# A change to a kernel

A Trainium2 kernel in Tile. Each change is traced through the code before it is run; then its result is given, and at the end why.

## The inputs

From the reference program:

~~~python
kernel_name = 'mk_sandwich_d2_jaxref_r8_b8f403'
~~~

The reference program's inputs, by name, type and shape:

~~~text
L0_attn_x: float32 [4, 1024, 128]
L0_attn_W_in: float32 [512, 128]
L0_attn_conv_w: float32 [256, 1, 3]
L0_attn_conv_b: float32 [256]
L0_attn_W_xproj: float32 [40, 256]
L0_attn_W_dt: float32 [256, 8]
L0_attn_b_dt: float32 [256]
L0_attn_A_log: float32 [256, 16]
L0_attn_D: float32 [256]
L0_attn_W_out: float32 [128, 256]
L0_ffn_gate_w: float32 [8, 128]
L0_ffn_W1: float32 [8, 128, 512]
L0_ffn_b1: float32 [8, 512]
L0_ffn_W2: float32 [8, 512, 128]
L0_ffn_b2: float32 [8, 128]
L0_ffn_sW1: float32 [128, 512]
L0_ffn_sb1: float32 [512]
L0_ffn_sW2: float32 [512, 128]
L0_ffn_sb2: float32 [128]
L1_attn_Wq: float32 [128, 512]
L1_attn_Wkv: float32 [128, 1024]
L1_attn_Wout: float32 [512, 128]
L1_attn_lambda_q1: float32 [32]
L1_attn_lambda_k1: float32 [32]
L1_attn_lambda_q2: float32 [32]
L1_attn_lambda_k2: float32 [32]
L1_attn_gamma: float32 [64]
L1_ffn_ln1_w: float32 [128]
L1_ffn_ln1_b: float32 [128]
L1_ffn_ln2_w: float32 [128]
L1_ffn_ln2_b: float32 [128]
L1_ffn_smha_sim: float32 [128, 8]
L1_ffn_smha_gates: float32 [8]
L1_ffn_q_proj: float32 [8, 128, 128]
L1_ffn_k_proj: float32 [8, 128, 128]
L1_ffn_v_proj: float32 [8, 128, 128]
L1_ffn_o_proj: float32 [8, 128, 128]
L1_ffn_moe_sim: float32 [128, 8]
L1_ffn_moe_gates: float32 [8]
L1_ffn_w1: float32 [8, 128, 128]
L1_ffn_w2: float32 [8, 128, 128]
~~~

## The kernel

This version passes the check below. Parts that the changes do not touch are left out, as marked.

~~~python
import math
from contextlib import ExitStack
import concourse.bass as bass
import concourse.tile as tile
from concourse import mybir
from concourse._compat import with_exitstack
from concourse.masks import make_causal_mask, make_identity
F32 = mybir.dt.float32
AF = mybir.ActivationFunctionType
ALU = mybir.AluOpType
AX = mybir.AxisListType
PSUM = bass.MemoryType.PSUM
DRAM = bass.MemoryType.DRAM
P = 128
B, T, C = 4, 1024, 128
NB = T // P
HALF = 512
# ... lines 18 to 20 left out
E, FF = 8, 512
NK = FF // P
H, HD = 8, 32
LAMBDA_INIT = 0.8 - 0.6 * math.exp(-0.3 * 1)
RMS_EPS = 1e-8
LAG = 3
QG = 2
V_CW, V_CB, V_BDT, V_D, V_A = 0, 3, 4, 5, 6
NV = V_A + NS
def bc(ap, shape):
    return ap.unsqueeze(len(shape) - 1).to_broadcast(shape)
@with_exitstack
def model_kernel(ctx: ExitStack, tc: tile.TileContext, a: dict, out: bass.AP):
    nc = tc.nc
    const = ctx.enter_context(tc.tile_pool(name="const", bufs=1))
    small = ctx.enter_context(tc.tile_pool(name="small", bufs=3))
    x_d = a["x"].rearrange("b (n p) c -> b p n c", p=P)
    out_d = out.rearrange("b (n p) c -> b p n c", p=P)
    xs = [const.tile([P, NB, C], F32, name=f"x{b}") for b in range(B)]
# ... lines 40 to 61 left out
    ident = const.tile([P, P], F32, name="ident")
    make_identity(nc, ident)
    eps = const.tile([P, 1], F32, name="eps")
    nc.vector.memset(eps, LN_EPS)
    before = const.tile([P, E, E], F32, name="before")
# ... lines 67 to 69 left out
    def ln_stats(src, n):
        st = small.tile([P, NB, 6], F32, name="ln_st")
        mv = small.tile([P, NB, 2], F32, name="ln_mv")
# ... lines 73 to 77 left out
        rs = small.tile([P, NB], F32, name="ln_rs")
        nc.vector.reciprocal(rs[:, 0:n], sd[:, 0:n])
        return mv, rs
    def layernorm(dst, src, n):
        mv, rs = ln_stats(src, n)
        for i in range(n):
            nc.vector.tensor_scalar(
                dst[:, i, :], src[:, i, :], mv[:, i, 0:1], rs[:, i : i + 1], ALU.subtract, ALU.mult
            )
    def add_layernorm(dst, src, n, pool):
        y = pool.tile([P, n, C], F32, name="ln_y")
        layernorm(y, src, n)
        nc.vector.tensor_tensor(dst, dst, y, ALU.add)
    def transpose_blocks(dst, src, n, pool, tag):
        for g in range(0, n, 4):
            ps = pool.tile([P, HALF], F32, name="tr_ps", tag=tag)
            m = min(4, n - g)
            for i in range(m):
                nc.tensor.transpose(ps[:, i * P : (i + 1) * P], src[:, g + i, :], ident)
            nc.scalar.copy(dst[:, g * P : (g + m) * P], ps[:, 0 : m * P])
# ... lines 98 to 122 left out
    f1 = tc.alloc_tile_pool(name="f1", bufs=1, side="right")
    f2 = tc.alloc_tile_pool(name="f2", bufs=2, side="right")
    with ExitStack() as ph:
        ps = ph.enter_context(tc.tile_pool(name="l0_ps", bufs=2, space=PSUM))
        ps_y = ph.enter_context(tc.tile_pool(name="m_psy", bufs=1, space=PSUM))
        ps_h = ph.enter_context(tc.tile_pool(name="f_psh", bufs=2, space=PSUM))
        ps_e = ph.enter_context(tc.tile_pool(name="f_pse", bufs=1, space=PSUM))
        ps_s = ph.enter_context(tc.tile_pool(name="m_pss", bufs=1, space=PSUM))
# ... lines 131 to 136 left out
        def mamba(p1, p2, p3):
            xnTs = {}
            def front(b, h):
                if h == 0:
                    xn = p1.tile([P, NB, C], F32, name="m_xn")
# ... lines 142 to 146 left out
                xnT, t0 = xnTs[b], h * HALF
                uc = p2.tile([P, 2, HALF], F32, name="m_uc")
                zs = p2.tile([P, 2, HALF], F32, name="m_zs")
                for j in range(2):
                    pp = ps.tile([P, HALF], F32, name="m_pp", tag="l0")
                    for k in range(3):
                        nc.tensor.matmul(
                            pp, w_u[:, k, j * P : (j + 1) * P], xnT[:, t0 + k : t0 + k + HALF], start=k == 0, stop=k == 2
                        )
                    pin(nc.scalar.activation(uc[:, j, :], pp, AF.Silu, bias=vec[:, j, V_CB : V_CB + 1]))
                for j in range(2):
                    pp = ps.tile([P, HALF], F32, name="m_pp", tag="l0")
                    nc.tensor.matmul(
                        pp, w_in[:, DE + j * P : DE + (j + 1) * P], xnT[:, t0 + 1 : t0 + 1 + HALF], start=True, stop=True
                    )
                    pin(nc.scalar.activation(zs[:, j, :], pp, AF.Silu))
                proj = p2.tile([NPROJ, HALF], F32, name="m_proj")
                pp = ps.tile([P, HALF], F32, name="m_pp", tag="l0")
                for j in range(2):
                    nc.tensor.matmul(pp[0:NPROJ, :], w_x[:, j, :], uc[:, j, :], start=j == 0, stop=j == 1)
                nc.scalar.copy(proj, pp[0:NPROJ, :])
                bc_d = dr.tile([NPROJ, HALF], F32, name="m_bcd")
                nc.sync.dma_start(bc_d, proj)
                delta = p2.tile([P, 2, HALF], F32, name="m_delta")
                du = p2.tile([P, 2, HALF], F32, name="m_du")
# ... lines 172 to 174 left out
                for j in range(2):
                    bdt = vec[:, j, V_BDT : V_BDT + 1]
                    pp = ps.tile([P, HALF], F32, name="m_pp", tag="l0")
                    nc.tensor.matmul(pp, w_dt[:, j * P : (j + 1) * P], proj[0:DTR, :], start=True, stop=True)
                    nc.scalar.activation(ex[:, j, :], pp, AF.Abs, bias=bdt)
                    nc.vector.tensor_scalar(delta[:, j, :], pp, bdt, 0.0, ALU.add, ALU.max)
                pin(nc.scalar.activation(ex, ex, AF.Exp, scale=-1.0))
                pin(nc.scalar.activation(lg, ex, AF.Ln, bias=1.0))
                nc.gpsimd.tensor_scalar(ro, ex, 1.0, -1.0, ALU.add, ALU.add)
                nc.gpsimd.tensor_tensor(ex, ex, ro, ALU.subtract)
                nc.vector.tensor_tensor(delta, delta, lg, ALU.add)
                nc.vector.tensor_tensor(delta, delta, ex, ALU.add)
                nc.vector.tensor_tensor(du, delta, uc, ALU.mult)
                return uc, zs, bc_d, delta, du
            ready = front(0, 0)
            yield 30
            for g in range(2 * B):
                b, h = g // 2, g % 2
                uc, zs, bc_d, delta, du = ready
                if h == 0:
                    state = p2.tile([P, 2, NS], F32, name="m_state")
                y_ps = [ps_y.tile([P, HALF], F32, name=f"m_y{j}") for j in range(2)]
                for n in range(NS):
# ... lines 198 to 201 left out
                    for j in range(2):
                        da = p3.tile([P, HALF], F32, name="m_da", bufs=6)
                        pin(nc.scalar.activation(da, delta[:, j, :], AF.Exp, scale=neg_a[:, j, n : n + 1]))
                        hb = p3.tile([P, HALF], F32, name="m_hb", bufs=6)
                        nc.gpsimd.tensor_tensor(hb, du[:, j, :], bt, ALU.mult)
                        hh = ps_s.tile([P, HALF], F32, name="m_hh")
                        nc.vector.tensor_tensor_scan(
                            hh, da, hb, 0.0 if h == 0 else state[:, j, n : n + 1], ALU.mult, ALU.add
                        )
                        if h == 0:
                            nc.vector.tensor_copy(state[:, j, n : n + 1], hh[:, HALF - 1 : HALF])
                        nc.vector.tensor_tensor(hb, hh, ct, ALU.mult)
                        nc.tensor.matmul(y_ps[j], ident, hb, start=n == 0, stop=n == NS - 1)
                    yield 5.2
                    if n == NS - 7 and g + 1 < 2 * B:
                        ready = front((g + 1) // 2, (g + 1) % 2)
                        yield 8
                y = uc
                for j in range(2):
                    nc.vector.scalar_tensor_tensor(
                        y[:, j, :], uc[:, j, :], vec[:, j, V_D : V_D + 1], y_ps[j], ALU.mult, ALU.add
                    )
                nc.vector.tensor_tensor(y, y, zs, ALU.mult)
                po = ps.tile([P, 4, C], F32, name="m_po", tag="l0")
                for i in range(4):
                    for j in range(2):
                        nc.tensor.matmul(po[:, i, :], y[:, j, i * P : (i + 1) * P], w_o[:, j, :], start=j == 0, stop=j == 1)
                add_layernorm(xs[b][:, h * 4 : h * 4 + 4, :], po, 4, small)
                yield None
        def experts(b, h):
            xh = xs[b][:, h * 4 : h * 4 + 4, :]
            xn = f2.tile([P, 4, C], F32, name="f_xn")
            layernorm(xn, xh, 4)
            xnT = f2.tile([P, HALF], F32, name="f_xnT")
            transpose_blocks(xnT, xn, 4, ps, "l0")
            lg = ps.tile([P, 4, E], F32, name="f_lg", tag="l0")
            for i in range(4):
                nc.tensor.matmul(lg[:, i, :], xnT[:, i * P : (i + 1) * P], gate_w, start=True, stop=True)
            mx = f1.tile([P, 4], F32, name="f_mx")
            nc.vector.tensor_reduce(mx, lg, AX.X, ALU.max)
            pr = f1.tile([P, 4, E], F32, name="f_pr")
            nc.vector.tensor_tensor(pr, lg, bc(mx, [P, 4, E]), ALU.subtract)
            pin(nc.scalar.activation(pr, pr, AF.Exp))
            s2 = f1.tile([P, 4, E], F32, name="f_s2")
            top2(s2, pr, 4, f1)
            nc.vector.tensor_tensor(pr, pr, s2, ALU.mult)
            comb = f1.tile([P, 4, E + 1], F32, name="f_comb")
            nc.vector.memset(comb[:, :, E : E + 1], 1.0)
            normalized(comb[:, :, 0:E], pr, 4, f1)
            combT = f2.tile([E + 1, HALF], F32, name="f_combT")
            tp = ps.tile([P, HALF], F32, name="f_ct", tag="l0")
            for i in range(4):
                nc.tensor.transpose(tp[0 : E + 1, i * P : (i + 1) * P], comb[:, i, :], ident)
            nc.scalar.copy(combT, tp[0 : E + 1, :])
            cb_d = dr.tile([E, HALF], F32, name="f_cbd")
            nc.sync.dma_start(cb_d, combT[0:E, :])
            yield 10
            def up(e):
                ht = f2.tile([P, NK, HALF], F32, name="f_ht")
                for k in range(NK):
                    hp = ps_h.tile([P, HALF], F32, name="f_hp")
                    nc.tensor.matmul(hp, w1[:, e, k * P : (k + 1) * P], xnT, start=True, stop=True)
                    i = e * NK + k
                    pin(nc.scalar.activation(ht[:, k, :], hp, AF.Gelu, bias=b1[:, i : i + 1]))
# ... lines 266 to 269 left out
            for i, e in enumerate(order):
                nxt = up(order[i + 1]) if e < E - 1 or e == E else None
                yp = ps_e.tile([P, HALF], F32, name="f_yp")
                if e == E:
                    nc.tensor.matmul(yp, b2, combT, start=True, stop=False)
                for k in range(NK):
                    nc.tensor.matmul(yp, w2[:, e, k, :], ht[:, k, :], start=k == 0 and e < E, stop=k == NK - 1)
                if e == E:
                    nc.scalar.copy(acc, yp)
                else:
                    cb = f2.tile([P, HALF], F32, name="f_cb")
                    nc.sync.dma_start(cb, cb_d[e, :].partition_broadcast(P))
                    nc.vector.tensor_tensor(cb, yp, cb, ALU.mult)
                    nc.gpsimd.tensor_tensor(acc, acc, cb, ALU.add)
                ht = nxt
                yield 10
            tp = ps.tile([P, 4, C], F32, name="f_tp", tag="l0")
            for i in range(4):
                nc.tensor.transpose(tp[:, i, :], acc[:, i * P : (i + 1) * P], ident)
            add_layernorm(xh, tp, 4, small)
        def side_by_side(m):
            ready, running, at_m, at_f = [], None, 0.0, 0.0
            while True:
                if running is None and ready:
                    running = experts(*ready.pop(0))
                    at_f = max(at_f, at_m)
                if running is not None and at_f <= at_m:
                    took = next(running, None)
                    if took is None:
                        running = None
                    else:
                        at_f += took
                    continue
                took = next(m, "end")
                if took == "end":
                    break
                if took is None:
                    ready.append(halves.pop(0))
                else:
                    at_m += took
            return running, ready
        halves = [(b, h) for b in range(B) for h in range(2)]
# ... lines 312 to 316 left out
        wb = ctx.enter_context(tc.tile_pool(name="wb", bufs=1, reuse_waits="tile"))
        w_q = load(wb, "w_q", [P, 2 * H * HD], a["w_q"], nc.sync)
        w_kv = load(wb, "w_kv", [P, 4 * H * HD], a["w_kv"], nc.sync)
        w_out = load(wb, "w_out", [P, 4, C], a["w_out"].rearrange("(k p) c -> p k c", p=P), nc.sync)
        lams = load(wb, "lams", [P, 4, HD], a["lams"].partition_broadcast(P).rearrange("p (k d) -> p k d", k=4), nc.sync)
        gam = load(wb, "gam", [P, 1], a["gam"].unsqueeze(1), nc.sync)
        lnw = load(wb, "lnw", [P, 4, C], a["lnw"].partition_broadcast(P).rearrange("p (k d) -> p k d", k=4), nc.sync)
        sims = load(wb, "sims", [P, 2 * E], a["sims"], nc.sync)
        gates = load(wb, "gates", [P, 2 * E], a["gates"].partition_broadcast(P), nc.sync)
        ew = {}
        for nm in ("q_proj", "k_proj", "v_proj", "o_proj", "e_w1", "e_w2"):
            ew[nm] = load(wb, nm, [P, E, P], a[nm].rearrange("e c h -> c e h"), nc.sync)
        for _ in running or ():
            pass
        for bh in ready:
            for _ in experts(*bh):
                pass
    f2.release()
    f1.release()
    wa.release()
    with ExitStack() as ph:
        p1 = ph.enter_context(tc.tile_pool(name="d1", bufs=1))
        p2 = ph.enter_context(tc.tile_pool(name="d2", bufs=2))
# ... lines 340 to 345 stand in the diff
        nc.vector.tensor_reduce(le, lm, AX.X, ALU.add)
        nc.scalar.activation(le, le, AF.Exp)
        nlam = p1.tile([P, 1], F32, name="d_nlam")
        nc.vector.tensor_tensor(nlam, le[:, 1:2], le[:, 0:1], ALU.subtract)
# ... lines 350 to 386 stand in the diff
                                g = slice((2 * s + c) * HD, (2 * s + c + 1) * HD)
                                if nm == "q":
# ... lines 389 to 517 stand in the diff
        ps = ph.enter_context(tc.tile_pool(name="r_ps", bufs=3, space=PSUM))
        ps_y = ph.enter_context(tc.tile_pool(name="r_psy", bufs=1, space=PSUM))
        ps_2 = ph.enter_context(tc.tile_pool(name="r_ps2", bufs=2, space=PSUM))
        causal = p1.tile([P, P], F32, name="causal")
        make_causal_mask(nc, causal, mask_val=-3.0e38)
        ones = p1.tile([P, P], F32, name="ones")
        nc.vector.memset(ones, 1.0)
        sq = p1.tile([P, 2 * E], F32, name="r_sq")
        nc.vector.tensor_tensor(sq, sims, sims, ALU.mult)
        cs = ps.tile([P, 2 * E], F32, name="r_cs", tag="rps")
        nc.tensor.matmul(cs, ones, sq, start=True, stop=True)
        nc.scalar.activation(sq, cs, AF.Sqrt)
        nc.vector.tensor_scalar_max(sq, sq, 1e-12)
        rq = p1.tile([P, 2 * E], F32, name="r_rq")
        nc.vector.reciprocal(rq, sq)
        simn = p1.tile([P, 2 * E], F32, name="r_simn")
        nc.vector.tensor_tensor(simn, sims, rq, ALU.mult)
        nc.scalar.activation(gates, gates, AF.Sigmoid)
        sel4 = p1.tile([P, E, P], F32, name="sel4")
        for g in range(4):
            rows = slice(g * 32, (g + 1) * 32)
            nc.vector.tensor_copy(sel4[rows, :, :], bc(ident[rows, g * 32 : g * 32 + E], [32, E, P]))
        def spread_rows(w, nm, bufs):
            wT = p1.tile([P, T], F32, name=nm, bufs=bufs)
            for g in range(2):
                tp = ps.tile([P, HALF], F32, name="r_tw", tag="rps")
                for i in range(4):
                    nc.tensor.transpose(tp[:, i * P : (i + 1) * P], w[:, g * 4 + i, :, :].rearrange("p a c -> p (a c)"), ident)
                nc.scalar.copy(wT[:, g * HALF : (g + 1) * HALF], tp)
            return wT
        def spread(wT, e, h):
            out = ps_2.tile([P, 2, HALF], F32, name="r_bp", tag="rps2")
            for j in range(2):
                g = (e % 4 + j) * 32
                nc.tensor.matmul(
                    out[:, j, :],
                    sel4[g : g + 32, e + j, :],
                    wT[g : g + 32, h * HALF : (h + 1) * HALF],
                    start=True,
                    stop=True,
                )
            return out
        def weighted(src, wT, h, nm):
            ts = [p1.tile([P, 4, HALF], F32, name=nm, bufs=2) for _ in range(2)]
            for e in range(0, E, 2):
                bp = spread(wT, e, h)
                nc.vector.tensor_tensor(
                    ts[e // 4][:, e % 4 : e % 4 + 2, :], bp, src.unsqueeze(1).to_broadcast([P, 2, HALF]), ALU.mult
                )
            return ts
        def affine(t, k):
            for o, op in ((0, ALU.mult), (1, ALU.add)):
                w = lnw[:, k + o, :].unsqueeze(1).to_broadcast([P, NB, C])
                nc.vector.tensor_tensor(t, t, w, op)
        def gating(rw, nT, n, k):
            sq = p2.tile([P, NB, C], F32, name="g_sq", tag="r_pt")
            nc.scalar.activation(sq, n, AF.Square)
            nn = p1.tile([P, NB], F32, name="g_nn")
            nc.vector.tensor_reduce(nn, sq, AX.X, ALU.add)
            nc.scalar.activation(nn, nn, AF.Sqrt)
            nc.vector.tensor_scalar_max(nn, nn, 1e-12)
            rn = p1.tile([P, NB], F32, name="g_rn")
            nc.vector.reciprocal(rn, nn)
            lp = ps.tile([P, NB, E], F32, name="g_lp", tag="rps")
# ... lines 582 to 584 left out
            nc.vector.tensor_tensor(l, lp, bc(rn, [P, NB, E]), ALU.mult)
            nc.vector.tensor_tensor(l, l, gates[:, k * E : (k + 1) * E].unsqueeze(1).to_broadcast([P, NB, E]), ALU.subtract)
# ... lines 587 to 604 left out
        def batch(b):
# ... lines 606 to 617 left out
            wT = spread_rows(rw, "r_wT", 2)
            yield 11
            qkv = {nm: p1.tile([P, T], F32, name=f"r_{nm}", bufs=1 if nm == "v_proj" else 2) for nm in ("q_proj", "k_proj", "v_proj")}
            for h in range(2):
                cols = slice(h * HALF, (h + 1) * HALF)
                ns = weighted(nT[:, cols], wT, h, "r_ns")
                yield 3
                for nm in ("q_proj", "k_proj", "v_proj"):
                    pp = ps.tile([P, HALF], F32, name="r_pp", tag="rps")
# ... lines 627 to 634 left out
            hs = xin
            se = p1.tile([P, NB], F32, name="r_se")
            ri = p1.tile([P, NB], F32, name="r_ri")
            for h in range(2):
                pT = p1.tile([P, NB, 4, P], F32, name="r_pT")
                for qb in range(h * 4, h * 4 + 4):
                    nk = (qb + 1) * P
                    sp = ps_2.tile([P, T], F32, name="r_sp", tag="rps2")
                    for c in range(0, nk, HALF):
                        cols = slice(c, min(c + HALF, nk))
                        nc.tensor.matmul(sp[:, cols], q[:, qb * P : nk], k[:, cols], start=True, stop=True)
                    nc.vector.tensor_tensor(sp[:, qb * P : nk], sp[:, qb * P : nk], causal, ALU.add)
                    m = small.tile([P, 1], F32, name="r_m")
                    nc.vector.tensor_reduce(m, sp[:, 0:nk], AX.X, ALU.max)
                    nc.vector.tensor_scalar_mul(m, m, -SC)
                    pt = p2.tile([P, T], F32, name="r_pt")
                    nc.scalar.activation(pt[:, 0:nk], sp[:, 0:nk], AF.Exp, bias=m, scale=SC, accum_out=se[:, qb : qb + 1])
                    tp = ps_2.tile([P, NB, P], F32, name="r_tp", tag="rps2")
                    for kb in range(qb + 1):
                        nc.tensor.transpose(tp[:, kb, :], pt[:, kb * P : (kb + 1) * P], ident)
                    nc.scalar.copy(pT[:, 0 : qb + 1, qb - h * 4, :], tp[:, 0 : qb + 1, :])
                    yield 3 + qb * 0.5
                op = ps.tile([P, 4, P], F32, name="r_op", tag="rps")
                for kb in range(h * 4 + 4):
                    lo = max(0, kb - h * 4)
                    nc.tensor.matmul(
                        op[:, lo:, :], v[:, kb * P : (kb + 1) * P], pT[:, kb, lo:, :], start=kb == 0, stop=kb == h * 4 + 3
                    )
                oT = p1.tile([P, HALF], F32, name="r_oT", tag="r_half")
                nc.scalar.copy(oT, op.rearrange("p a c -> p (a c)"))
                nc.vector.reciprocal(ri[:, h * 4 : h * 4 + 4], se[:, h * 4 : h * 4 + 4])
                yield 5
                as_ = weighted(oT, wT, h, "r_as")
                yield 3
                for i in range(4):
                    po = ps.tile([P, C], F32, name="r_po", tag="rps")
                    for e in range(E):
                        nc.tensor.matmul(po, as_[e // 4][:, e % 4, i * P : (i + 1) * P], ew["o_proj"][:, e, :], start=e == 0, stop=e == E - 1)
                    n = h * 4 + i
                    nc.vector.scalar_tensor_tensor(hs[:, n, :], po, ri[:, n : n + 1], xin[:, n, :], ALU.mult, ALU.add)
                    yield 2.5
            n2 = p1.tile([P, NB, C], F32, name="r_n", bufs=2)
            layernorm(n2, hs, NB)
            affine(n2, 2)
            yield 6
            nT = p1.tile([P, T], F32, name="r_nT", bufs=2)
            transpose_blocks(nT, n2, NB, ps, "rps")
            yield 3
            gating(rw, nT, n2, 1)
            wT = spread_rows(rw, "r_wT2", 1)
            yield 11
            for h in range(2):
                cols = slice(h * HALF, (h + 1) * HALF)
                yp = ps_y.tile([P, HALF], F32, name="r_yp")
                def up(e):
                    it = p2.tile([P, 2, HALF], F32, name="r_it")
                    for j in range(2):
                        ip = ps.tile([P, HALF], F32, name="r_ip", tag="rps")
                        nc.tensor.matmul(ip, ew["e_w1"][:, e + j, :], nT[:, cols], start=True, stop=True)
                        nc.scalar.activation(it[:, j, :], ip, AF.Gelu)
                    nc.vector.tensor_tensor(it, it, spread(wT, e, h), ALU.mult)
                    return it
                it = up(0)
                for e in range(0, E, 2):
                    nxt = up(e + 2) if e < E - 2 else None
                    for j in range(2):
                        nc.tensor.matmul(yp, ew["e_w2"][:, e + j, :], it[:, j, :], start=e + j == 0, stop=e + j == E - 1)
                    it = nxt
                    yield 4
                yT = p1.tile([P, 4, P], F32, name="r_yT", tag="r_half")
                nc.vector.tensor_copy(yT.rearrange("p a c -> p (a c)"), yp)
                tp = ps.tile([P, 4, C], F32, name="r_tp2", tag="rps")
                for i in range(4):
                    nc.tensor.transpose(tp[:, i, :], yT[:, i, :], ident)
                blk = slice(h * 4, h * 4 + 4)
                nc.vector.tensor_tensor(hs[:, blk, :], hs[:, blk, :], tp, ALU.add)
                add_layernorm(xs[b][:, blk, :], hs[:, blk, :], 4, small)
                nc.sync.dma_start(out_d[b, :, blk, :], xs[b][:, blk, :])
                yield 4
        LEAD = 60
        waiting = list(range(B))
        streams = [[0.0, batch(waiting.pop(0))], [float(LEAD), batch(waiting.pop(0))]]
        while streams:
            st = min(streams, key=lambda x: x[0])
            took = next(st[1], None)
            if took is not None:
                st[0] += took
            elif waiting:
                st[1] = batch(waiting.pop(0))
            else:
                streams.remove(st)
def kernel(**inputs):
    import numpy as np
    import concourse.bacc as bacc
    from concourse.bass_utils import run_bass_kernel_spmd as run
# ... lines 730 to 735 left out
    arrays = {
        "x": L0("attn_x"),
        "w_in": L0("attn_W_in").T,
# ... lines 739 to 748 left out
        "conv": L0("attn_conv_w")[:, 0, :].T.reshape(-1),
        "w_x": np.concatenate([w_x[nb:], w_x[:nb]], axis=0).T,
        "w_dt": L0("attn_W_dt").T,
        "w_o": L0("attn_W_out").T,
        "gate_w": L0("ffn_gate_w").T,
        "w1": L0("ffn_W1"),
        "sw1": L0("ffn_sW1"),
        "b1": np.concatenate([L0("ffn_b1"), L0("ffn_sb1")[None]], axis=0).reshape(-1, P).T,
# ... lines 757 to 760 left out
        "w_kv": L1("attn_Wkv"),
        "w_out": L1("attn_Wout"),
# ... lines 763 to 780 left out
    res = nc.dram_tensor("out_dram", (B, T, C), F32, kind="ExternalOutput").ap()
# ... lines 782 to 785 left out
~~~

## The check

Each version is built for the chip and then run in the instruction-level simulator with its race detector on. The run must end, and the outputs must be finite and agree with the reference within bounds. A version can fail by a data race, a semaphore race, a deadlock, NaN or inf, wrong values, a read of memory that it has not written, or a refusal by the build. The simulator fills memory that was never written with NaN and refuses most reads of bytes that still belong to an earlier tile. Tile gives a tile its slot at its first write; tiles of one tag take their slots in the order in which the code first writes them, while other ready work may be reordered; a deadlock over slots is found when the kernel is built. The race detector takes semaphore waits and drains, with what follows from them, as order. Queue order serves between TensorE's matmuls and transposes, except in the row-tile case below; on another engine it does not order a compute instruction's write after an earlier compute instruction's read, whatever the distance. It also counts as data races, when nothing orders them, two engines on one PSUM bank and 32-partition quadrant, reads included; two matmuls from different row tiles of one tiling mode into one bank and quadrant; and two Pool instructions in which different Q7 cores both read or both write the same 16 partitions, the cores being counted from each operand's start partition. A wait on an engine's compute instruction covers its earlier compute instructions. Most reads of SBUF or PSUM bytes last written under another tensor's name are refused, padding included.

## Change 1, to the kernel above

~~~diff
--- before.py
+++ after.py
@@ -340,6 +340,16 @@
         dr = ph.enter_context(tc.tile_pool(name="d_dram", bufs=2, space=DRAM))
         ps_s = ph.enter_context(tc.tile_pool(name="d_pss", bufs=3, space=PSUM))
         ps_v = ph.enter_context(tc.tile_pool(name="d_psv", bufs=2, space=PSUM))
+        mvs = p1.tile([P, B * NB, 2], F32, name="d_mvs")
+        for b in range(B):
+            st = p2.tile([P, NB, 6], F32, name="d_st")
+            for i in range(NB):
+                nc.vector.bn_stats(st[:, i, :], xs[b][:, i, :])
+                nc.vector.bn_aggr(mvs[:, b * NB + i, :], st[:, i, :])
+        rss = p1.tile([P, B * NB], F32, name="d_rss")
+        for part in (slice(0, (B - 1) * NB), slice((B - 1) * NB, B * NB)):
+            nc.scalar.activation(rss[:, part], mvs[:, part, 1], AF.Sqrt, bias=eps)
+            nc.vector.reciprocal(rss[:, part], rss[:, part])
         lm = p1.tile([P, 2, HD], F32, name="d_lm")
         nc.vector.tensor_tensor(lm, lams[:, 0:4:2, :], lams[:, 1:4:2, :], ALU.mult)
         le = p1.tile([P, 2], F32, name="d_le")
@@ -350,37 +360,47 @@
         nc.vector.tensor_scalar_add(nlam, nlam, -LAMBDA_INIT)
         for k in range(4):
             nc.vector.tensor_scalar(w_out[:, k, :], w_out[:, k, :], gam, 1.0 - LAMBDA_INIT, ALU.mult, ALU.mult)
-        for b in range(B):
-            xn = p1.tile([P, NB, C], F32, name="d_xn")
-            layernorm(xn, xs[b], NB)
-            xnT = p1.tile([P, T], F32, name="d_xnT")
-            transpose_blocks(xnT, xn, NB, ps_v, "dpv")
-            v = p1.tile([P, NB, 2 * H * HD], F32, name="d_v")
-            for i in range(NB):
-                pp = ps_v.tile([P, HALF], F32, name="d_pp", tag="dpv")
-                nc.tensor.matmul(pp, xnT[:, i * P : (i + 1) * P], w_kv[:, 2 * H * HD :], start=True, stop=True)
-                nc.scalar.copy(v[:, i, :], pp)
-            oT = p1.tile([P, 4, T], F32, name="d_oT")
-            ses = p1.tile([P, NB, H, 2], F32, name="d_ses", bufs=2)
-            qk = {}
-            def queries_keys(hp):
+        sum2 = p1.tile([P, 16, 2], F32, name="d_sum2")
+        nc.vector.memset(sum2, 0.0)
+        for a in range(2):
+            nc.vector.memset(sum2[a * 64 : (a + 1) * 64, :, a : a + 1], 1.0)
+        sel2 = p1.tile([P, 2, 64], F32, name="d_sel2")
+        for g in range(4):
+            rows = slice(g * 32, (g + 1) * 32)
+            nc.vector.tensor_copy(sel2[rows, :, :], bc(ident[rows, g * 32 : g * 32 + 2], [32, 2, 64]))
+        class Batch:
+            def __init__(self, b):
+                self.b, self.qk, self.v, self.oT = b, {}, {}, {}
+                self.ses = p2.tile([P, NB, H, 2], F32, name="d_ses")
+            def front(self):
+                xn = p1.tile([P, NB, C], F32, name="d_w")
+                for i in range(NB):
+                    n = self.b * NB + i
+                    nc.vector.tensor_scalar(
+                        xn[:, i, :], xs[self.b][:, i, :], mvs[:, n, 0:1], rss[:, n : n + 1], ALU.subtract, ALU.mult
+                    )
+                self.xnT = p1.tile([P, T], F32, name="d_xnT")
+                for g in range(2):
+                    def turn(ps, g=g):
+                        for i in range(4):
+                            nc.tensor.transpose(ps[:, i * P : (i + 1) * P], xn[:, g * 4 + i, :], ident)
+                    yield turn, lambda ps, g=g: nc.scalar.copy(self.xnT[:, g * HALF : (g + 1) * HALF], ps)
+            def heads(self, hp):
                 for a in range(2):
                     q = p2.tile([P, T], F32, name="d_q", bufs=4)
                     k = p2.tile([P, HALF], F32, name="d_k", bufs=4)
-                    qk[2 * hp + a] = q, k
+                    self.qk[2 * hp + a] = q, k
                 for w, sc, nm in ((w_q, HD**-0.5, "q"), (w_kv, 1.0, "k")):
-                    st = p2.tile([P, T], F32, name=f"d_{nm}s", bufs=1)
+                    st = p1.tile([P, T], F32, name="d_qks")
                     for c in range(2):
                         cols = slice(c * HALF, (c + 1) * HALF)
-                        pp = ps_v.tile([P, HALF], F32, name="d_pp", tag="dpv")
-                        nc.tensor.matmul(pp, w[:, hp * P : (hp + 1) * P], xnT[:, cols], start=True, stop=True)
-                        nc.vector.tensor_scalar_mul(st[:, cols], pp, sc)
-                        if c == 0:
-                            yield
+                        def project(ps):
+                            nc.tensor.matmul(ps, w[:, hp * P : (hp + 1) * P], self.xnT[:, cols], start=True, stop=True)
+                        yield project, lambda ps: nc.scalar.activation(st[:, cols], ps, AF.Copy, scale=sc)
                     fl = dr.tile([P, T], F32, name=f"d_{nm}f")
                     nc.sync.dma_start(fl, st)
                     for a in range(2):
-                        q, k = qk[2 * hp + a]
+                        q, k = self.qk[2 * hp + a]
                         for s in range(2):
                             src = slice((2 * a + s) * HD, (2 * a + s + 1) * HD)
                             for c in range(2):
@@ -389,129 +409,235 @@
                                     nc.sync.dma_start(q[g, :], fl[src, :])
                                 else:
                                     nc.sync.dma_start(k[g, :], fl[src, c * HALF : (c + 1) * HALF])
-                    yield
-            class Unit:
-                def __init__(self, h, qb, wT):
-                    self.h, self.qb, self.wT = h, qb, wT
-                    self.sp, self.pe = [], []
-                    self.se = ses[:, qb, h, :]
-                def products(self):
-                    q, k = qk[self.h]
-                    for s in range(2):
-                        sp = ps_s.tile([P, T], F32, name="d_sp")
-                        for c in range(2):
-                            g = slice((2 * s + c) * HD, (2 * s + c + 1) * HD)
+                v = self.v[hp] = p2.tile([P, NB, P], F32, name="d_v")
+                for g in range(2):
+                    def project(ps):
+                        for i in range(4):
+                            t0 = (g * 4 + i) * P
                             nc.tensor.matmul(
-                                sp[:, c * HALF : (c + 1) * HALF],
-                                q[g, self.qb * P : (self.qb + 1) * P],
-                                k[g, :],
+                                ps[:, i * P : (i + 1) * P],
+                                self.xnT[:, t0 : t0 + P],
+                                w_kv[:, 2 * H * HD + hp * P : 2 * H * HD + (hp + 1) * P],
                                 start=True,
                                 stop=True,
                             )
-                        self.sp.append(sp)
-                def exponents(self, s):
-                    m = small.tile([P, 1], F32, name="d_m", bufs=6)
-                    nc.vector.tensor_reduce(m, self.sp[s], AX.X, ALU.max, negate=True)
-                    pt = p2.tile([P, T], F32, name=f"d_pt{s}", tag=f"d_pt{s}", bufs=LAG + 2 - s)
-                    nc.scalar.activation(pt, self.sp[s], AF.Exp, bias=m, accum_out=self.se[:, s : s + 1])
-                    self.pe.append(pt)
-                def factor(self):
-                    self.cf = small.tile([P, 1], F32, name="d_cf", bufs=6)
-                    nc.vector.reciprocal(self.cf, self.se[:, 1:2])
-                    nc.vector.tensor_scalar(self.cf, self.cf, self.se[:, 0:1], nlam, ALU.mult, ALU.mult)
-                def combined(self):
-                    p, p_2 = self.pe
-                    if self.h % 2 == 0:
-                        nc.gpsimd.tensor_scalar_mul(p_2, p_2, self.cf)
-                        nc.gpsimd.tensor_tensor(p, p, p_2, ALU.add)
-                    else:
-                        nc.vector.scalar_tensor_tensor(p, p_2, self.cf, p, ALU.mult, ALU.add)
-                def turned(self, c):
-                    a, qi = self.h % 2, self.qb % QG
-                    tp = ps_v.tile([P, 4, P], F32, name="d_tp", tag="dpv")
-                    for i in range(4):
-                        kb = c * 4 + i
-                        nc.tensor.transpose(tp[:, i, :], self.pe[0][:, kb * P : (kb + 1) * P], ident)
-                    nc.scalar.copy(self.wT[c][:, :, a, qi * P : (qi + 1) * P], tp)
-                def values(self, c):
-                    hp, g = self.h // 2, self.qb // QG
-                    op = ps_v.tile([P, QG * P], F32, name="d_op", tag="dpv")
-                    for i in range(4):
-                        for a in range(2):
-                            h = 2 * hp + a
+                    yield project, lambda ps: nc.scalar.copy(v[:, g * 4 : g * 4 + 4, :].rearrange("p n c -> p (n c)"), ps)
+            def tail(self):
+                sp = p1.tile([P, NB * 4, 16, 2], F32, name="d_w")
+                s1 = self.ses[:, :, :, 0].rearrange("p n (j a) -> p (n j) a", a=2)
+                nc.vector.tensor_copy(sp, s1.unsqueeze(2).to_broadcast([P, NB * 4, 16, 2]))
+                sT = p1.tile([P, T], F32, name="d_sT")
+                rn = p1.tile([P, T], F32, name="d_rn")
+                for h in range(2):
+                    cols = slice(h * HALF, (h + 1) * HALF)
+                    def turn(ps):
+                        for i in range(4):
+                            blk = sp[:, (h * 4 + i) * 4 : (h * 4 + i + 1) * 4, :, :]
+                            nc.tensor.transpose(ps[:, i * P : (i + 1) * P], blk.rearrange("p j r a -> p (j r a)"), ident)
+                    yield turn, lambda ps: nc.scalar.activation(sT[:, cols], ps, AF.Copy, scale=RMS_EPS)
+                for h in range(2):
+                    cols = slice(h * HALF, (h + 1) * HALF)
+                    sq = p1.tile([P, 4, HALF], F32, name="d_w")
+                    for j in range(4):
+                        nc.scalar.activation(sq[:, j, :], self.oT[j][:, cols], AF.Square)
+                        if j == 1:
+                            yield None
+                    yield None
+                    def sums(ps):
+                        for j in range(4):
                             nc.tensor.matmul(
-                                op[a * 64 : (a + 1) * 64, :],
-                                v[:, c * 4 + i, h * 64 : (h + 1) * 64],
-                                self.wT[c][:, i, a, :],
-                                start=i == 0,
-                                stop=i == 3,
+                                ps[j * 32 : (j + 1) * 32, :],
+                                sum2.rearrange("p r a -> p (r a)"),
+                                sq[:, j, :],
+                                start=True,
+                                stop=True,
                             )
-                    dst = oT[:, hp, g * QG * P : (g + 1) * QG * P]
-                    if c == 0:
-                        nc.vector.tensor_copy(dst, op)
-                    else:
-                        nc.vector.tensor_tensor(dst, dst, op, ALU.add)
-            for _ in queries_keys(0):
-                pass
-            with tc.manual_schedule():
-                units, last = [], H * NB - 1
-                prep = iter(())
-                for n in range(H * NB + LAG + QG + 1):
-                    if n <= last:
-                        hp, g, qi, a = n // (2 * NB), n // (2 * QG), n // 2 % QG, n % 2
-                        if n % (2 * NB) == 0 and hp < H // 2 - 1:
-                            prep = queries_keys(hp + 1)
-                        if n % (2 * QG) == 0:
-                            wT = [p2.tile([P, 4, 2, QG * P], F32, name=f"d_wT{c}") for c in range(2)]
-                        u = Unit(2 * hp + a, g * QG % NB + qi, wT)
-                        units.append(u)
+                    yield sums, lambda ps: nc.scalar.copy(rn[:, cols], ps)
+                nc.scalar.activation(rn, rn, AF.Sqrt, scale=1.0 / (2 * HD))
+                nc.gpsimd.tensor_tensor(rn, rn, sT, ALU.add)
+                yield None
+                nc.vector.reciprocal(rn, rn)
+                yield None
+                for h in range(2):
+                    cols = slice(h * HALF, (h + 1) * HALF)
+                    for j in range(4):
+                        rows = slice(j * 32, (j + 1) * 32)
+                        def spread(ps):
+                            nc.tensor.matmul(
+                                ps, sel2[rows, :, :].rearrange("k a c -> k (a c)"), rn[rows, cols], start=True, stop=True
+                            )
+                        yield spread, lambda ps: nc.vector.tensor_tensor(
+                            self.oT[j][:, cols], self.oT[j][:, cols], ps, ALU.mult
+                        )
+                pr = p1.tile([P, NB, C], F32, name="d_w")
+                mv = p1.tile([P, NB, 2], F32, name="d_mv")
+                st = p2.tile([P, NB, 6], F32, name="d_st")
+                for i in range(NB):
+                    def project(ps):
+                        for j in range(4):
+                            nc.tensor.matmul(
+                                ps[:, 0:C], self.oT[j][:, i * P : (i + 1) * P], w_out[:, j, :], start=j == 0, stop=j == 3
+                            )
+                    yield project, lambda ps: nc.scalar.copy(pr[:, i, :], ps[:, 0:C])
+                    nc.vector.bn_stats(st[:, i, :], pr[:, i, :])
+                    nc.vector.bn_aggr(mv[:, i, :], st[:, i, :])
+                rs = p1.tile([P, NB], F32, name="d_rs")
+                nc.scalar.activation(rs, mv[:, :, 1], AF.Sqrt, bias=eps)
+                yield None
+                nc.vector.reciprocal(rs, rs)
+                for g in range(2):
+                    for i in range(g * 4, g * 4 + 4):
+                        nc.vector.tensor_scalar(
+                            pr[:, i, :], pr[:, i, :], mv[:, i, 0:1], rs[:, i : i + 1], ALU.subtract, ALU.mult
+                        )
+                    yield None
+                nc.vector.tensor_tensor(xs[self.b], xs[self.b], pr, ALU.add)
+        class Unit:
+            def __init__(self, batch, h, qb, wT):
+                self.batch, self.h, self.qb, self.wT = batch, h, qb, wT
+                self.pe = [None, None]
+                self.se = batch.ses[:, qb, h, :]
+            def products(self):
+                q, k = self.batch.qk[self.h]
+                self.sp = [ps_s.tile([P, T], F32, name="d_sp") for _ in range(2)]
+                for s in (1, 0):
+                    for c in range(2):
+                        g = slice((2 * s + c) * HD, (2 * s + c + 1) * HD)
+                        nc.tensor.matmul(
+                            self.sp[s][:, c * HALF : (c + 1) * HALF],
+                            q[g, self.qb * P : (self.qb + 1) * P],
+                            k[g, :],
+                            start=True,
+                            stop=True,
+                        )
+            def maximum(self, s):
+                self.m = small.tile([P, 1], F32, name="d_m", bufs=6)
+                nc.vector.tensor_reduce(self.m, self.sp[s], AX.X, ALU.max, negate=True)
+            def exponents(self, s):
+                pt = self.pe[s] = p2.tile([P, T], F32, name=f"d_pt{s}", tag=f"d_pt{s}", bufs=LAG + 2 - 2 * s)
+                nc.scalar.activation(pt, self.sp[s], AF.Exp, bias=self.m, accum_out=self.se[:, s : s + 1])
+            def factor(self):
+                self.cf = small.tile([P, 1], F32, name="d_cf", bufs=6)
+                nc.vector.reciprocal(self.cf, self.se[:, 1:2])
+                nc.vector.tensor_scalar(self.cf, self.cf, self.se[:, 0:1], nlam, ALU.mult, ALU.mult)
+            def combined(self):
+                p, p_2 = self.pe
+                if self.h % 2 == 0:
+                    nc.gpsimd.tensor_tensor(p_2, p_2, self.cf.to_broadcast([P, T]), ALU.mult)
+                    nc.gpsimd.tensor_tensor(p, p, p_2, ALU.add)
+                else:
+                    nc.vector.scalar_tensor_tensor(p, p_2, self.cf, p, ALU.mult, ALU.add)
+            def turned(self, c):
+                a, qi = self.h % 2, self.qb % QG
+                tp = ps_v.tile([P, 4, P], F32, name="d_tp", tag="dpv")
+                for i in range(4):
+                    kb = c * 4 + i
+                    nc.tensor.transpose(tp[:, i, :], self.pe[0][:, kb * P : (kb + 1) * P], ident)
+                nc.scalar.copy(self.wT[c][:, :, a, qi * P : (qi + 1) * P], tp)
+            def values(self, c):
+                hp, g = self.h // 2, self.qb // QG
+                op = ps_v.tile([P, QG * P], F32, name="d_op", tag="dpv")
+                for i in range(4):
+                    for a in range(2):
+                        nc.tensor.matmul(
+                            op[a * 64 : (a + 1) * 64, :],
+                            self.batch.v[hp][:, c * 4 + i, a * 64 : (a + 1) * 64],
+                            self.wT[c][:, i, a, :],
+                            start=i == 0,
+                            stop=i == 3,
+                        )
+                if hp not in self.batch.oT:
+                    self.batch.oT[hp] = p2.tile([P, T], F32, name="d_oT", bufs=6)
+                dst = self.batch.oT[hp][:, g * QG * P : (g + 1) * QG * P]
+                if c == 0:
+                    nc.vector.tensor_copy(dst, op)
+                else:
+                    nc.vector.tensor_tensor(dst, dst, op, ALU.add)
+        def begin(steps):
+            both = next(steps, None)
+            if both is None:
+                return lambda: None
+            ps = ps_v.tile([P, HALF], F32, name="d_x", tag="dpv")
+            both[0](ps)
+            return lambda: both[1](ps)
+        def chain(*gens):
+            for g in gens:
+                yield from g
+        BU = H * NB
+        PU = 2 * NB
+        batches = [Batch(0)]
+        for both in chain(batches[0].front(), batches[0].heads(0)):
+            ps = ps_v.tile([P, HALF], F32, name="d_x", tag="dpv")
+            both[0](ps)
+            both[1](ps)
+        with tc.manual_schedule():
+            units, last = [], B * BU - 1
+            prep = tail = iter(())
+            for n in range(last + LAG + QG + 2):
+                bi, r = n // BU, n % BU
+                u, old = None, units[n - 1] if 0 <= n - 1 <= last else None
+                if n <= last:
+                    hp, g, qi, a = r // PU, r // (2 * QG), r // 2 % QG, r % 2
+                    batch = batches[bi]
+                    if r % PU == 0:
+                        if hp < H // 2 - 1:
+                            prep = batch.heads(hp + 1)
+                        elif bi < B - 1:
+                            batches.append(Batch(bi + 1))
+                            prep = chain(batches[-1].front(), batches[-1].heads(0))
+                    if n % (2 * QG) == 0:
+                        wT = [p2.tile([P, 4, 2, QG * P], F32, name=f"d_wT{c}") for c in range(2)]
+                    u = Unit(batch, 2 * hp + a, g * QG % NB + qi, wT)
+                    units.append(u)
+                if bi > 0 and r == LAG + QG + 3:
+                    tail = batches[bi - 1].tail()
+                took = lambda: None
+                if n % 2 == 0:
+                    if u:
                         u.products()
+                        took = begin(prep)
+                    took()
+                    if u:
+                        u.maximum(0)
+                    if old:
+                        old.factor()
+                    if 0 <= n - LAG <= last:
+                        units[n - LAG].turned(0)
+                    if u:
                         u.exponents(0)
-                    if 0 <= n - 1 <= last:
-                        units[n - 1].factor()
-                    if n <= last:
-                        next(prep, None)
+                        u.maximum(1)
+                    if 0 <= n - LAG <= last:
+                        units[n - LAG].turned(1)
+                    if u:
+                        u.exponents(1)
+                    if old:
+                        old.combined()
+                else:
+                    took = begin(tail)
+                    if u:
+                        u.products()
+                    took()
+                    if u:
+                        u.maximum(0)
+                        u.exponents(0)
+                    if old:
+                        old.factor()
+                        old.combined()
                     for c in range(2):
                         m = n - LAG - 1 - c * QG
                         if 0 <= m <= last and m % (2 * QG) == 2 * QG - 1:
                             units[m].values(c)
                     if 0 <= n - LAG <= last:
+                        units[n - LAG].turned(1)
                         units[n - LAG].turned(0)
-                        units[n - LAG].turned(1)
-                    if 0 <= n - 1 <= last:
-                        units[n - 1].combined()
-                    if n <= last:
+                    if u:
+                        u.maximum(1)
                         u.exponents(1)
-            r1 = p1.tile([P, NB, H], F32, name="d_r1")
-            nc.vector.reciprocal(r1, ses[:, :, :, 0])
-            at = v.rearrange("p n (h d) -> p n h d", h=H)
-            ss = p1.tile([P, NB, H], F32, name="d_ss")
-            for i in range(NB):
-                tp = ps_v.tile([P, H, 2 * HD], F32, name="d_tp2", tag="dpv")
-                for j in range(4):
-                    nc.tensor.transpose(tp[:, 2 * j : 2 * j + 2, :].rearrange("p a c -> p (a c)"), oT[:, j, i * P : (i + 1) * P], ident)
-                nc.vector.tensor_tensor(at[:, i, :, :], tp, bc(r1[:, i, :], [P, H, 2 * HD]), ALU.mult)
-                sq = p2.tile([P, H, 2 * HD], F32, name="d_sq", tag="d_pt1", bufs=LAG + 1)
-                nc.scalar.activation(sq, at[:, i, :, :], AF.Square)
-                nc.vector.tensor_reduce(ss[:, i, :], sq, AX.X, ALU.add)
-            nc.scalar.activation(ss, ss, AF.Sqrt, scale=1.0 / (2 * HD))
-            nc.vector.tensor_scalar_add(ss, ss, RMS_EPS)
-            rn = p1.tile([P, NB, H], F32, name="d_rn")
-            nc.vector.reciprocal(rn, ss)
-            aT = oT
-            for i in range(NB):
-                nc.vector.tensor_tensor(at[:, i, :, :], at[:, i, :, :], bc(rn[:, i, :], [P, H, 2 * HD]), ALU.mult)
-                tp = ps_v.tile([P, 4, P], F32, name="d_tp3", tag="dpv")
-                for j in range(4):
-                    nc.tensor.transpose(tp[:, j, :], at[:, i, 2 * j : 2 * j + 2, :].rearrange("p a c -> p (a c)"), ident)
-                nc.scalar.copy(aT[:, :, i * P : (i + 1) * P], tp)
-            for g in range(2):
-                po = ps_v.tile([P, 4, C], F32, name="d_po", tag="dpv")
-                for i in range(4):
-                    t0 = (g * 4 + i) * P
-                    for j in range(4):
-                        nc.tensor.matmul(po[:, i, :], aT[:, j, t0 : t0 + P], w_out[:, j, :], start=j == 0, stop=j == 3)
-                add_layernorm(xs[b][:, g * 4 : g * 4 + 4, :], po, 4, small)
+        for both in batches[-1].tail():
+            if both:
+                ps = ps_v.tile([P, HALF], F32, name="d_x", tag="dpv")
+                both[0](ps)
+                both[1](ps)
     with ExitStack() as ph:
         p1 = ph.enter_context(tc.tile_pool(name="r1", bufs=1))
         p2 = ph.enter_context(tc.tile_pool(name="r2", bufs=2))
~~~

### Trace

1. The diff, hunk by hunk.
   - Hunk 1 adds `d_mvs`, `d_st` and `d_rss`: LayerNorm statistics for all batches.
   - Hunk 2 adds the constants `d_sum2` and `d_sel2` and a `Batch` class. `front` uses `d_w`, `d_xnT` and PSUM tag `dpv`. `heads` uses `d_q`, `d_k`, `d_qks` and the DRAM tile.
   - Hunk 3 adds the per-pair `d_v`, and `tail` with `d_w`, `d_sT`, `d_rn`, `d_mv` and `d_rs`.
   - It rewrites `Unit`: `d_pt1` gets 3 slots and `d_oT` gets `bufs=6`.
   - One loop over all B*64 units replaces the per-batch loop. It takes `begin(prep)` on even n and `begin(tail)` on odd n.

2. Statistics. `bn_stats` writes `st[:, i, :]` before `bn_aggr` reads it, and `rss` is written in two slices, 0:24 and 24:32, so all 32 columns are covered. `front` reads `n = b*8+i`, at most 31. This closes.

3. Constants. `sum2` is fully memset, then column `a` of its last dimension, in all 16 repeats, is set to 1 on each 64-partition half. `sel2` is filled by four 32-row copies, 0 to 127. Every byte is written before use.

4. Closures. Could `project` or its lambda see a later `cols` or `g`? `begin` calls `both[0](ps)` at once, and the returned lambda is called by `took()` in the same trip, before the generator is resumed. The late-bound names still hold their values.

5. Preparation pace. `heads` yields 4 projections and 2 value steps, 6 in all. A pair spans PU = 16 units, which gives 8 even trips. `front` plus `heads` is 8 steps on r = 48, 50, ..., 62. Everything is emitted by r = 62, before the next batch begins, so preparation keeps pace.

6. PSUM. `d_sp` takes 3 slots of 2 banks and `dpv` takes 2 slots of 1, making 8 banks. In `sums`, four column tiles write disjoint 32-partition quadrants of one bank with all 128 rows as contraction, so the row tile does not change. In `spread`, row tile j changes from step to step, but two consecutive steps take separate `d_x` tiles. `products` sends its four row groups to four banks. Within one tile no bank is shared between row tiles.

7. SBUF in bytes, per partition.
   - d1: 8192 (`d_w`) + 4*4096 (`d_xnT`, `d_qks`, `d_sT`, `d_rn`) + about 1440 = 26016.
   - d2: 384 + 1024 + 16384 + 8192 + 8192 + 20480 + 12288 + 32768 + 24576 = 124288.
   - `xs` 16384 and `wb` about 35488.
   - Printed constants 800, and `small` about 7600 with `ln_y`.
   - The sum is about 210576, against the 208 KiB = 212992 that the Trainium skill page on SBUF gives as usable. It fits by the printed lines. Lines 40 to 61 are left out and may add constants, so this does not decide.

8. Pace of the tail. It is set at `r == LAG + QG + 3`, which is 8, and only the odd branch calls `begin(tail)`, once per trip. Step k therefore runs at r = 9 + 2(k-1). The yields are:
   - 2 turns, steps 1-2 (r = 9, 11);
   - 3 per half for squares and sums, steps 3-8 (r = 13 to 23);
   - 2 `None`, steps 9-10 (r = 25, 27);
   - 8 spreads, steps 11-18 (r = 29 to 43);
   - 8 projections, steps 19-26 (r = 45 to 59);
   - 3 `None`, steps 27-29 (r = 61 to 65).

   The final add into `xs` comes at step 30, r = 67, already inside the next batch.

9. Slots of `d_oT`. Are six enough? `values(0)` on unit m runs at n = m + 4 and allocates when its pair is new.
   - Batch 0 allocates four, for pairs 0 to 3.
   - Batch 1 pair 0: m = 64+3, r = 7, the fifth.
   - Pair 1: m = 64+19, r = 23, the sixth.
   - Pair 2: m = 64+35, r = 39, n = 103, the seventh.

   The seventh needs the slot of batch 0's `oT[0]`. That tile is still read and written by `spread` until r = 43, and read by `self.oT[j][:, i * P : (i + 1) * P]` for j = 0 in every projection until step 26 at r = 59, n = 123. So the first write `nc.vector.tensor_copy(dst, op)` at n = 103 waits for accesses that the code emits up to 20 trips later.

10. Could the later accesses go ahead of that copy? The loop stands in `tc.manual_schedule()`, which suggests emission order. Even if other ready work may move, at n = 103 `op` holds a `dpv` slot until that copy reads it. The later tiles of `dpv` (among them the `tp` tiles and the tail's `d_x`) must be first written in code order through two slots. The next `values` for this same pair, c = 1 at n = 105, evicts its `op` by an add into the same `dst`, so it also cannot finish. Both `dpv` slots are then held, and batch 0's projections at n = 109 to 123 can never obtain a PSUM slot. The cycle is closed: new `oT` slot, old `oT` release, projection, `dpv` slot, copy into new `oT`.

11. The single slot of `d_w`. The tail's `pr` takes it at step 19, r = 45, and keeps it to r = 67. At r = 48 of batch 1, `bi < B - 1` holds and batch 2's `front` writes `xn = p1.tile([P, NB, C], F32, name="d_w")`. That write waits for `pr`, whose remaining projections use `dpv` tiles ordered after `front`'s own `turn` tile, and that tile needs `xn`. This is a second cycle of the same kind, independent of step 9.

12. Other places. `d_pt1` has 3 slots, and its tile is last read by `combined` on the following trip, so it is fine. `d_ses` has two slots: batch 2's first write comes at n = 128, after batch 0's `tail` read it at n = 73. The `self.cf.to_broadcast([P, T])` operand on Pool is SBUF with a zero step. These close.

13. Weighing. The two slot cycles follow from counts of printed lines and hold on every schedule that keeps the order within a tag. The `d_oT` one is met first, at n = 103. Such a cycle would be found when the kernel is built, before any value is compared. The space total is near its limit but fits as printed. The forecast is a deadlock over slots.

Verdict before the run: it deadlocks (chance of passing: 4 in 100).

### Result

The version deadlocked.

~~~text
DeadlockException: Deadlock detected!
Tile d_oT_10243 (needed by I-10244, InstTensorCopy from kernel.py::553) is waiting for a slot of tag 'd_oT' (without tag= or offset=, a tile's tag is its name) of pool 'd2' (bufs=6); all of that tag's slots are held by d_oT_6393, d_oT_7021, d_oT_7649, d_oT_8283, d_oT_8928, d_oT_9594.
Tile d_tp_10291 (needed by I-10292, InstMatmult from kernel.py::535) is waiting for a slot of tag 'dpv' of pool 'd_psv' (bufs=2); all of that tag's slots are held by d_op_10234, d_x_10280.
If the tiles on a line above must be live at the same time, raise bufs= for their tag or give some of them another tag.
  line 908, in kernel: with tile.TileContext(nc) as tc:
~~~

## Trying a fix

Step 9 found it: `d_oT_10243` is the seventh `d_oT` tile, and the six listed holders fill `bufs=6`. Step 10's `dpv` block is real, through `d_op_10234` and `d_x_10280`. Step 11's `d_w` cycle shares the root, a tail advanced on odd trips only; bringing its steps forward mends both.

~~~diff
--- before.py
+++ after.py
@@ -598,4 +598,5 @@
                         took = begin(prep)
                     took()
+                    begin(tail)()
                     if u:
                         u.maximum(0)
~~~

With one tail step per trip from r = 8, step k runs at r = 7 + k. The projections end at r = 33, before the seventh `d_oT` at r = 39; the tail ends at r = 37, before `front` needs `d_w` at r = 48. Each even-trip `d_x` is evacuated at once, and no buffer is added. The risk is an error that the deadlock hid. Chance of passing: 77 in 100.

The patched version passed the check.

The run confirms that the build now orders the whole loop and that the outputs agree; it was not run on a chip. It does not show that the `d_w` cycle of step 11 existed, since the first message names only `d_oT` and `dpv`. The patch cures the fault. It gives up part of the spacing: even trips may now carry a `prep` step and a tail step together.

## Why change 1 failed

The check's text gives the rule that tiles of one tag are first written in code order; a new tile cannot wait for a slot whose last use itself waits for work that the new tile's write holds up, as here through the two slots of `dpv`. Before the change `d_oT` was one tile per batch, and the closing transposes and projections followed the unit loop at once. All its reads were emitted before the next batch wrote it.

On a chip. The build stops while the instructions are being ordered, so no program exists and nothing reaches a chip.

The trace in hindsight. The forecast was right; step 9 decided it, by the seventh tile at n = 103. Step 9's "still read and written by `spread` until r = 43" is false for `oT[0]`: its last spread is step 15, r = 37, and only the projections hold it after that. Step 10 names the wrong second holder of `dpv`, the `op` of c = 1 at n = 105: the message shows a `d_x` tile there, likely that of the `prep` step of n = 104. With the engines kept in emission order, its `nc.scalar.copy` stands behind `exponents(1)` of n = 103, which needs the `maximum(1)` emitted on the Vector engine after the held `tensor_copy`. The result settles step 10's doubt about reordering, and the space total of step 7 did not decide. Step 11's `d_w` cycle was not run alone; the patched version lacks it, since its tail ends at r = 37, before `front` starts at r = 48.

To carry over. When per-batch work is spread over the next batch's trips, number each deferred step's last read of a rotating tile and compare it with the trip in which the tile that needs its slot is first written. Where the read comes later, ask whether it waits for anything that this write holds up.
